# A change to a kernel

A Trainium2 kernel in raw Bass for eight cores. Each change is traced through the code before it is run; then its result is given, and at the end why.

## The inputs

From the reference program:

~~~python
kernel_name = 'mk_prb_d2_jaxref_r8_466ff4'
~~~

The reference program's inputs, by name, type and shape, before any split over the cores:

~~~text
L0_attn_u: float32 [2, 1024, 256]
L0_attn_W_in: float32 [256, 1288]
L0_attn_conv_w: float32 [768, 4]
L0_attn_conv_b: float32 [768]
L0_attn_dt_bias: float32 [8]
L0_attn_A_log: float32 [8]
L0_attn_D_param: float32 [8]
L0_attn_norm_w: float32 [512]
L0_attn_W_out: float32 [512, 256]
L0_ffn_w_gate_up: float32 [2048, 256]
L0_ffn_w_proj: float32 [256, 1024]
L1_attn_W_qkv: float32 [768, 256]
L1_attn_b_qkv: float32 [768]
L1_attn_W_out: float32 [256, 256]
L1_attn_b_out: float32 [256]
L1_ffn_weight: float32 [256, 256]
L1_ffn_bias: float32 [256]
L1_ffn_ln_gamma: float32 [256]
L1_ffn_ln_beta: float32 [256]
~~~

## The kernel

This version passes the check below. Parts that the changes do not touch are left out, as marked.

~~~python
from contextlib import ExitStack
import concourse.bass as bass
from concourse import mybir
F32 = mybir.dt.float32
BF16 = mybir.dt.bfloat16
F16 = mybir.dt.float16
ALU = mybir.AluOpType
ACT = mybir.ActivationFunctionType
AX = mybir.AxisListType
P = 128
B, L, D = 2, 1024, 256
NCORES = 8
KD = D // P
SPAN = 512
SPANS = L // SPAN
TT = SPAN // P
NT = L // P
DI, DS, NH, HD, TAPS = 512, 128, 8, 64, 4
CONV = DI + 2 * DS
NXC, NZ = CONV // P, DI // P
FH = 1024
NJ = FH // P
GROUP = 64
AH, AD = 16, 16
HG = 4
# ... lines 26 to 32 stand in the diff
SHARE = NCORES // B
QN = L // SHARE
QS = QN // SPANS
QB = P // SHARE
UNIT_TILES = [[[0], [1, 3], [2]], [[0], [1], [2], [3], [4], [5, 7], [6]]]
# ... lines 38 to 43 stand in the diff
def maximum_steps():
    def look(part, gr):
        return [("look", part, HG * gr + h) for h in range(HG)]
# ... lines 47 to 65 left out
        steps.extend(step for at, step in due if at == n)
# ... lines 67 to 96 left out
QK_COLS = [2 * QS, SPAN, SPAN]
# ... lines 98 to 119 left out
LAST_TILES = [range(0, 2), range(2, 3), range(3, TT)]
# ... lines 121 to 130 left out
def build(nc, u, W_in, conv_w, conv_b, dt_bias, A_log, D_param, norm_w, W_out0, w_gate_up, w_proj,
          W_qkv, b_qk, b_v, W_out1, b_out1, w_ffn, b_ffn, gamma, beta, own, unseen1, unseen2, out):
    with ExitStack() as ctx:
        def sb(name, shape, dt=F32):
# ... lines 135 to 141 stand in the diff
        wqkvT = sb("wqkvT", [P, KD, 3 * D])
        wo1T = sb("wo1T", [P, GROUPS, D])
        wfT = sb("wfT", [P, KD, D], BF16)
        identf = sb("identf", [P, P])
        identb = sb("identb", [P, P], BF16)
        upper = sb("upper", [P, P])
# ... lines 148 to 150 left out
        sums_of = sb("sums_of", [P, P])
# ... lines 152 to 166 stand in the diff
        gam = sb("gam", [P, KD])
        bet = sb("bet", [P, KD])
        x = sb("x", [P, NT, D])
        xn = sb("xn", [P, TT, D])
        xnT = sb("xnT", [P, KD, SPAN])
# ... lines 172 to 186 left out
        kst = [m.bitcast(BF16).rearrange("p (h t) -> p h t", h=AH) for m in (arena_a[:, 3072:7168], arena_b[:, 0:4096])]
# ... lines 188 to 193 left out
        xs = xs_mem[:, :].rearrange("p (i t) -> p i t", i=NXC)
# ... lines 195 to 204 left out
        h32 = sb("h32", [P, 3, SPAN])
        hsq = sb("hsq", [P, 2, SPAN])
        hacc = sb("hacc", [P, SPAN])
        btok, gm = arena_d[:, 0:128], arena_d[:, 128:256]
        xw, sdec = arena_d[:, 768:1280], arena_d[:, 1280:1792]
        state = arena_d[:, 1792:2816].rearrange("p (m e) -> p m e", m=2)
# ... lines 211 to 214 left out
        qst = [m.bitcast(BF16).rearrange("p (h q) -> p h q", h=AH) for m in (
            h32[:, 0:2, :].rearrange("p a b -> p (a b)"), arena_d[:, 0:1024])]
        yacc = sb("yacc", [P, SPAN])
        junk = [m.bitcast(BF16) for m in (hacc[:, :], h32[:, 2, :])]
        mx = sb("mx", [P, 3, AH])
# ... lines 220 to 226 stand in the diff
        veps = sb("veps", [P, NT])
        rstd = sb("rstd", [P, NT])
# ... lines 229 to 233 left out
        bank_g = ctx.enter_context(nc.psum_tensor("bank_g", [P, 512], F32))
# ... lines 235 to 242 stand in the diff
    sem = g.sem
# ... lines 244 to 261 left out
    ld_gu, ld_win, ld_conv, ld_small, ld_ffn = (
        [sem(f"ld_gu{i}") for i in range(pieces)], sem("ld_win"), sem("ld_conv"), sem("ld_small"), sem("ld_ffn"))
# ... lines 264 to 268 left out
    cleared, made, aexp_ready, nega_ready = sem("cleared"), sem("made"), sem("aexp_ready"), sem("nega_ready")
    first_stat, first_var, first_rstd, first_xn = sem("first_stat"), sem("first_var"), sem("first_rstd"), sem("first_xn")
    wo0_scaled, bo_joined, bv_wide, bv_full, bo_ready = (
# ... lines 272 to 285 stand in the diff
            sp.dma_start(dst, src).then_inc(ld_conv, 16)
        sp.dma_start(stage[2].rearrange("p (j d) -> p j d", d=D), g.w_proj.rearrange("(j p) d -> p j d", p=P)).then_inc(ld_gu[2], 16)
        sp.dma_start(st_f, g.w_ffn.rearrange("(k p) o -> p k o", p=P)).then_inc(ld_ffn, 16)
        for dst, src in (
            (g.wo0[:, :, :], g.W_out0.rearrange("(i p) n -> p i n", p=P)),
            (g.wqkvT[:, :, :], g.W_qkv.rearrange("(k p) n -> p k n", p=P)),
            (g.wo1T[:, :, :].rearrange("p g n -> p (g n)"), g.W_out1),
            (g.sel[:, :], g.own),
            (g.mask1[:, :], g.unseen1),
# ... lines 295 to 303 left out
        ):
            sp.dma_start(dst, src).then_inc(ld_small, 16)
    def small_loaded(engine):
        engine.wait_ge(ld_small, 16 * small_loads)
    def constants(pool):
# ... lines 309 to 315 stand in the diff
        pool.memset(ones, 1.0).then_inc(cleared, 1)
        pool.memset(g.raw[0][:, :, 0:3], 0.0).then_inc(cleared, 1)
        pool.wait_ge(cleared, cleared_count)
        for block, (base, step) in enumerate(((GROUP - 1, -1), (-GROUP, 1))):
            cols = slice(GROUP * block, GROUP * (block + 1))
            pool.affine_select(out=g.pairs[:, cols], in_=g.pairs[:, cols], compare_op=ALU.is_ge, fill=0.0, base=base,
                               pattern=[[0, GROUP]], channel_multiplier=step).then_inc(made, 1)
        pool.affine_select(out=g.identf[:, :], in_=g.identf[:, :], compare_op=ALU.not_equal, fill=1.0, base=0,
                           pattern=[[-1, P]], channel_multiplier=1).then_inc(made, 1)
        pool.affine_select(out=g.upper[:, :], in_=g.upper[:, :], compare_op=ALU.is_ge, fill=0.0, base=0,
                           pattern=[[1, P]], channel_multiplier=-1).then_inc(made, 1)
# ... lines 327 to 333 stand in the diff
        engine.wait_ge(made, made_count)
# ... lines 335 to 412 left out
        nc.vector.tensor_reduce(fsum, st_f, AX.XY, ALU.add, apply_absolute_value=True).then_inc(fsum_ready, 1)
# ... lines 414 to 441 left out
    cols = slice(TT * s, TT * (s + 1))
# ... lines 443 to 449 left out
def one_sequence(nc, m):
    g = type("Mem", (), m)
    sem = g.sem
    x_loaded, x_out = [sem("x_loaded0"), sem("x_loaded1")], sem("x_out")
    setup = setup_weights(nc, g)
    ln_stat, ln_var, ln_rstd, xn_ready = sem("ln_stat"), sem("ln_var"), sem("ln_rstd"), sem("xn_ready")
# ... lines 456 to 462 stand in the diff
        sem("conv_first"), sem("conv_tap"), sem("xs_ready"), sem("halo_ready"))
    decay_rel, decay_ready, edec_ready, wend_diff, wend_exp = (
        sem("decay_rel"), sem("decay_ready"), sem("edec_ready"), sem("wend_diff"), sem("wend_exp"))
    cdec_ready, over_chunk = sem("cdec_ready"), sem("over_chunk")
    x_turned, bg_ready, s_full, y_full = sem("x_turned"), sem("bg_ready"), sem("s_full"), sem("y_full")
    xdt_ready, bg_read, xw_ready, m_ready = (
        sem("xdt_ready"), sem("bg_read"), sem("xw_ready"), sem("m_ready"))
    sdec_ready, state_ready, yv_ready, yf_ready = sem("sdec_ready"), sem("state_ready"), sem("yv_ready"), sem("yf_ready")
    hhi_ready, hlo_ready = sem("hhi_ready"), sem("hlo_ready")
    hsq_ready, hacc_ready = sem("hsq_ready"), sem("hacc_ready")
# ... lines 473 to 480 stand in the diff
    q_loaded = [sem(f"q_loaded{s}") for s in range(SPANS)]
    k_loaded = [[sem(f"k_loaded{s}_{f}") for f in range(2)] for s in range(SPANS)]
    m_loaded = [sem(f"m_loaded{n}") for n in range(2 + GROUPS)]
    max_joined = sem("max_joined")
    st_full, exp_done, pv_done = sem("st_full"), sem("exp_done"), sem("pv_done")
    osb_ready, normalised = sem("osb_ready"), sem("normalised")
    bt_full, bt_read = sem("bt_full"), sem("bt_read")
# ... lines 488 to 504 left out
    def bank_of(tile):
        return mm[:, slot_of(place[tile]), :]
    def filled(engine, tile):
        engine.wait_ge(mm_full, place[tile] + 1)
    def evacuated(engine, tile):
        n = place[tile]
        engine.wait_ge(act_read if ring[n] == "act" else dve_read, reads(n, ring[n]))
    def ring_free(pe, tile):
        before = [n for n in range(place[tile]) if slot_of(n) == slot_of(place[tile])]
        if before:
            evacuated(pe, order[before[-1]])
# ... lines 516 to 520 left out
    def bank_t_read(engine, what, n):
        engine.wait_ge(bt_read, turns.index((what, n)) + 1)
# ... lines 523 to 526 left out
    def own_tokens(s):
        return g.xgf[:, s, :, :].rearrange("p k q -> p (k q)")
    def batch(n):
        return (0, range(AH // 2 * n, AH // 2 * (n + 1))) if n < 2 else (1, range(HG * (n - 2), HG * (n - 1)))
    def store_max(engine, n):
        T, heads = batch(n)
        bank_t_read(engine, "max", n)
        engine.dma_start(g.qst[T][KROWS:KROWS + MROWS, heads.start:heads.stop, :],
                         g.nm[0:MROWS * len(heads), n % 2, :]).then_inc(m_loaded[n], 16)
    xout = g.out.rearrange("(t p) d -> p t d", p=P)
    bank_t, bank_g, bank_y, bank_s, mm = g.bank_t, g.bank_g, g.bank_y, g.bank_s, g.mm
    score_banks = [bank_g, bank_y, mm[:, 2, :]]
    fin = [mm[:, 3, 0:D], mm[:, 0, 0:D]]
    layer0_done = ("mix", SPANS - 1, TT - 1)
    with nc.Block() as block:
        @block.sync
        def _(sp):
# ... lines 544 to 600 stand in the diff
            sp.dma_start(xout[:, 1, :], g.out_sb[:, 1, :]).then_inc(x_out, 16)
            sp.wait_ge(x_out, 16 * SPANS)
        @block.gpsimd
        def _(pool):
# ... lines 605 to 686 left out
            for f in range(TT):
                if f == 0:
                    pool.wait_ge(ln_rstd, 2 + len(LAST_TILES))
                pool.memset(g.kst[1][KROWS:KROWS + MROWS, HG * f:HG * (f + 1), :], 1.0).then_inc(stack_ones, 1)
            pool.wait_ge(stack_ones, 2 * TT)
            third_part(3)
            third_part(4)
            low_own(1)
            third_part(5)
            for n in range(1, 2 + GROUPS):
                store_max(pool, n)
        @block.scalar
        def _(act):
# ... lines 700 to 712 stand in the diff
                nc.scalar.activation(g.wend[:, 1, :], g.wend[:, 0, :], ACT.Exp).then_inc(wend_exp, 1)
                if c:
                    act.wait_ge(sdec_ready, c)
                nc.scalar.activation(g.wend[:, 2, :], g.bca[c % 2][:, :, P - 1], ACT.Exp).then_inc(over_chunk, 1)
            def decay_between(c):
# ... lines 718 to 723 stand in the diff
                nc.scalar.activation(g.edec[c % 2], g.bca[c % 2], ACT.Exp).then_inc(edec_ready, 1)
            def take_turned(s, k):
                tile = ("turn", s, k)
# ... lines 727 to 731 left out
                if k == KD - 1:
                    for kk in range(KD):
                        nc.scalar.copy(g.xhi[:, kk, :], bank_of(("turn", s, kk))).then_inc(act_read, 1)
            def take_dt(s):
                tile = ("dt", s, 0)
                filled(act, tile)
# ... lines 738 to 746 stand in the diff
                nc.scalar.activation(g.dtv[:, 1, :], g.dtv[:, 1, :], ACT.Ln, bias=1.0).then_inc(dt_act, 1)
# ... lines 748 to 785 left out
            def second_part(s, idx):
                qn = 3 * s + idx
                evacuated(act, ("k" if qn % 3 else "q", qn // 3, qn % 3))
                n, idx = QK_COLS[qn % 3], qn % 3
                nc.scalar.copy(qkp(g, idx, 1)[:, 0:n], g.hsq[:, qn % 2, 0:n]).then_inc(q2_ready, 1)
            def take_qk(s, idx):
# ... lines 792 to 798 stand in the diff
                                                    ACT.Identity, bias=g.bqk[:, f:f + 1])
                else:
                    last = nc.scalar.activation(qkp(g, idx, 0), bank_of(tile), ACT.Identity, bias=g.bqk[:, 1 + idx:2 + idx])
                last.then_inc(q1_ready, 1)
# ... lines 803 to 812 stand in the diff
            for k in range(KD):
# ... lines 814 to 830 left out
            for s in range(SPANS):
                decay_exponents(TT * s, range(NH))
# ... lines 833 to 838 stand in the diff
                        act.wait_ge(yf_ready, TT * s)
                    nc.scalar.activation(g.zs[:, i, :], bank_of(("z", s, i)), ACT.Silu).then_inc(act_read, 1)
# ... lines 841 to 864 left out
                for j in range(NJ):
# ... lines 866 to 873 left out
                    for i in range(2 * j, min(2 * j + 2, NXC)):
# ... lines 875 to 880 stand in the diff
                    if c:
# ... lines 882 to 925 left out
        def _(dve):
# ... lines 927 to 932 left out
            def low_turned(s):
                for k in range(KD):
# ... lines 935 to 949 stand in the diff
                dve.wait_ge(conv_first, cn + 1)
                if i == 0 and s:
                    nc.vector.tensor_copy(g.raw[1][:, :, 0:3], g.raw[0][:, :, SPAN:SPAN + 3]).then_inc(halo_ready, 1)
# ... lines 953 to 959 left out
            def convolve_pair(first):
# ... lines 961 to 964 left out
                for w in range(TAPS - 1):
                    for m, i in enumerate(pair):
                        if w:
                            dve.wait_ge(conv_tap, 3 * first + 2 * (w - 1) + m + 1)
                        nc.vector.scalar_tensor_tensor(
# ... lines 970 to 975 stand in the diff
                nc.vector.tensor_tensor(g.wend[:, 0, :], g.bca[c % 2][:, :, P - 1], g.dtok[:, c % TT, 0:NH],
# ... lines 977 to 991 left out
            def gate_output(c):
# ... lines 993 to 996 left out
                for i in range(NZ):
                    nc.vector.scalar_tensor_tensor(
                        out=g.yv[:, i, :], in0=g.xs[:, i, P * cc:P * (cc + 1)], scalar=g.dpar[:, i:i + 1],
                        in1=bank_y[:, P * i:P * (i + 1)], op0=ALU.mult, op1=ALU.add).then_inc(yv_ready, 1)
                dve.wait_ge(yv_ready, NZ * (c + 1))
                if s and cc == 0:
                    filled(dve, ("mix", s - 1, TT - 1))
# ... lines 1004 to 1009 stand in the diff
                    nc.vector.tensor_tensor(g.sdec[:, :].rearrange("p (h e) -> p h e", h=NH),
                                            g.state[:, (c - 1) % 2, :].rearrange("p (h e) -> p h e", h=NH),
                                            g.wend[:, 2, :].unsqueeze(2).broadcast_to(wide_h), ALU.mult).then_inc(sdec_ready, 1)
# ... lines 1013 to 1017 left out
            def third_part(qn):
                n, idx = QK_COLS[qn % 3], qn % 3
# ... lines 1020 to 1114 left out
            work = {"turn": lambda s, _: low_turned(s), "dt": lambda s, _: step_sizes(s), "conv": convolve,
                    "turnq": lambda s, _: low_own(s), "k": split_qk, "q": split_qk,
                    "third": lambda s, i: third_part(3 * s + i), "look": maximum, "split": split_first,
                    "max": lambda _, n: take_max(n), "proj": add_projected}
            def by_token(s):
# ... lines 1120 to 1129 stand in the diff
            setup.to_bf16_early(dve, 0)
            setup.to_bf16_early(dve, 1)
# ... lines 1132 to 1152 left out
            for s in range(SPANS):
# ... lines 1154 to 1163 left out
                def steps_times_x(c):
                    cc = c % TT
                    dve.wait_ge(x_turned, c + 1)
                    if c >= 2:
                        dve.wait_ge(y_full, c - 1)
                    nc.vector.tensor_tensor(g.xdt[c % 2].rearrange("p (h e) -> p h e", h=NH),
# ... lines 1170 to 1175 stand in the diff
                        dve.wait_ge(s_full, c)
                    nc.vector.tensor_tensor(g.xw[:, :].rearrange("p (h e) -> p h e", h=NH),
                                            g.xdt[c % 2].rearrange("p (h e) -> p h e", h=NH),
                                            g.wend[:, 1, :].unsqueeze(2).broadcast_to(wide_h), ALU.mult).then_inc(xw_ready, 1)
                def mask_and_decay(c):
                    dve.wait_ge(decay_ready, c + 1)
                    dve.wait_ge(bg_read, 2 * (c + 1))
                    nc.vector.tensor_tensor(g.decay[c % 2], g.decay[c % 2],
                                            g.gm[:, :].unsqueeze(1).broadcast_to([P, NH, P]), ALU.mult).then_inc(m_ready, 1)
# ... lines 1185 to 1206 stand in the diff
                        else:
# ... lines 1208 to 1226 left out
                for cc in range(TT):
# ... lines 1228 to 1233 left out
                    if cc:
                        decay_rows(c)
                        mask_and_decay(c)
# ... lines 1237 to 1247 stand in the diff
                        state_rows(c + 1)
# ... lines 1249 to 1317 left out
        def _(pe):
            def turn(out, src):
                rows = src.shape[0]
                return nc.tensor.transpose(out, src, g.identf[0:rows, 0:rows])
# ... lines 1322 to 1331 left out
            def project(tile, c0, cols):
                ring_free(pe, tile)
                pe.wait_ge(xnT_ready, KD * (tile[1] + 1))
                for k in range(KD):
# ... lines 1336 to 1341 stand in the diff
                    for k in range(KD):
                        for part in (g.xhi, g.xlo):
                            last = nc.tensor.matmul(bank_of(tile), g.wguT[:, k, col:col + P], part[:, k, :],
                                                    start=(k == 0 and part is g.xhi), stop=(k == KD - 1 and part is g.xlo))
                    last.then_inc(mm_full, 1)
            def project_hidden(s, i):
                tile, cols = ("proj", s, i), slice(P * i, P * (i + 1))
# ... lines 1349 to 1385 left out
            def mix(s, i):
# ... lines 1387 to 1396 left out
                last.then_inc(mm_full, 1)
# ... lines 1398 to 1406 stand in the diff
                    pe.wait_ge(hss_var, SPANS)
                    pe.wait_ge(bg_read, 2 * NT)
                    pe.wait_ge(yv_ready, NZ * NT)
# ... lines 1410 to 1416 left out
            def turn_max(n):
                rows = MROWS * len(batch(n)[1])
                bank_t_free(pe, "max", n)
                pe.wait_ge(m_split, 4 * (n + 1))
                nc.tensor.transpose(bank_t[:, :].bitcast(BF16)[0:rows, 0:P], g.mparts[:, n % 2, 0:rows],
# ... lines 1422 to 1428 stand in the diff
                    "v": lambda _, t: value_tile(t), "max": lambda _, n: turn_max(n)}
            def sum_partitions(acc, at, done):
# ... lines 1431 to 1434 left out
            setup.group_sums(pe, 0)
# ... lines 1436 to 1452 stand in the diff
                cols = slice(P * cc, P * (cc + 1))
                pe.wait_ge(xs_ready, NXC * (s + 1))
                if c:
                    pe.wait_ge(xdt_ready, c)
# ... lines 1457 to 1463 stand in the diff
                    pe.wait_ge(yss_var, 1)
                if cc == 2:
                    pe.wait_ge(hacc_ready, NJ * (s + 1))
# ... lines 1467 to 1473 stand in the diff
                if i == 0:
# ... lines 1475 to 1480 left out
            for s in range(SPANS):
# ... lines 1482 to 1495 left out
                for cc in range(TT):
                    c, cols = TT * s + cc, slice(P * cc, P * (cc + 1))
# ... lines 1498 to 1508 stand in the diff
                        for kind, span, i in FILLERS[s][cc][1]:
# ... lines 1510 to 1515 left out
                    for h in range(NH):
                        i, half = divmod(h, 2)
                        dst = bank_y[HD * half:HD * (half + 1), P * i:P * (i + 1)]
# ... lines 1519 to 1528 left out
                if s == 0:
                    for i in range(TT):
# ... lines 1531 to 1537 stand in the diff
            for kind, span, i in AFTER_NORM:
# ... lines 1539 to 1545 left out
            def scores_less_max(n):
                T, gr, tiles = UNITS[n]
# ... lines 1548 to 1558 left out
                at, diagonal = 0, []
                for kt in tiles:
                    q0, nq = queries(T, kt)
                    for h in range(HG):
# ... lines 1563 to 1569 stand in the diff
                    at += nq
                for at in diagonal:
# ... lines 1572 to 1575 left out
            def values(n):
                T, gr, tiles = UNITS[n]
# ... lines 1578 to 1625 left out
def qkp(g, slot, part):
    v = g.arena_a[:, 0:3072].bitcast(BF16)
    at = (3 * slot + part) * SPAN
    return v[:, at:at + SPAN]
def xn_of(g, s):
    return g.xnT if s == 0 else g.xparts[:, :].bitcast(F32).rearrange("p (k t) -> p k t", k=KD)
def kernel(L0_attn_u, L0_attn_W_in, L0_attn_conv_w, L0_attn_conv_b, L0_attn_dt_bias, L0_attn_A_log,
# ... lines 1633 to 1639 left out
    def by_partition(v):
        return _np.asarray(v).reshape(-1, P).T
    def by_head(v):
# ... lines 1643 to 1662 stand in the diff
        "w_ffn": _np.asarray(L1_ffn_weight).T,
# ... lines 1664 to 1688 left out
~~~

## The check

Each version is built for the chip and then run in the instruction-level simulator with its race detector on. The run must end, and the outputs must be finite and agree with the reference within bounds. A version can fail by a data race, a semaphore race, a deadlock, NaN or inf, wrong values, a read of memory that it has not written, or a refusal by the build. The simulator fills memory that was never written with NaN and refuses most reads of bytes that still belong to an earlier tile.

## Change 1, to the kernel above

~~~diff
--- before.py
+++ after.py
@@ -26,7 +26,6 @@
 GROUPS = AH // HG
 VW = 32
 BLOCKS = [(0, 2), (1, 1), (2, 0), (0, 1), (1, 0), (0, 0)]
-RUNS = [(0, 3), (3, 2), (5, 1)]
 KROWS = len(BLOCKS) * AD
 MROWS = 3
 NEG = -1.0e30
@@ -38,6 +37,8 @@
 UNITS = [(T, gr, tiles) for T in range(SPANS) for gr in range(GROUPS) for tiles in UNIT_TILES[T]]
 CLOSES = [n for n, unit in enumerate(UNITS) if n + 1 == len(UNITS) or UNITS[n + 1][:2] != unit[:2]]
 NPROB = 6
+def q_place(head):
+    return 2 * (head % (AH // 2)) + head // (AH // 2)
 def queries(T, kt):
     first = QB * (kt % TT) if kt // TT == T else 0
     return first, QS - first
@@ -135,7 +136,7 @@
             return ctx.enter_context(nc.sbuf_tensor(name, shape, dt))
         def sem(name):
             return ctx.enter_context(nc.semaphore(name))
-        win = sb("win", [P, KD, 2 * DI + 2 * DS + NH])
+        win = sb("win", [P, KD, 2 * DI + 2 * DS + VW])
         wguT = sb("wguT", [P, KD, 2 * FH], BF16)
         wpT = sb("wpT", [P, NJ, D], BF16)
         wo0 = sb("wo0", [P, NZ, D])
@@ -152,15 +153,15 @@
         ones1 = sb("ones1", [P, 1])
         pairs = sb("pairs", [P, P], BF16)
         fstat = sb("fstat", [P, 3])
-        astat = sb("astat", [NH, 2])
+        astat = sb("astat", [P, 2])
         mhalf = sb("mhalf", [P, NT])
-        restart = sb("restart", [NH, SPAN])
+        all_ones = sb("all_ones", [P, P])
         cw = sb("cw", [P, NXC, TAPS])
         cb = sb("cb", [P, NXC])
         nw = sb("nw", [P, NZ])
         dpar = sb("dpar", [P, NZ])
-        dtb = sb("dtb", [NH, 1])
-        nega = sb("nega", [NH, 1])
+        dtb = sb("dtb", [P, 1])
+        nega = sb("nega", [P, 1])
         bqk = sb("bqk", [P, 4])
         bv = sb("bv", [P, GROUPS])
         bo = sb("bo", [P, D])
@@ -220,7 +221,7 @@
         nm = sb("nm", [MROWS * AH, 2, P], BF16)
         mrest = sb("mrest", [P, 2, AH])
         mparts = sb("mparts", [P, 2, MROWS * AH], BF16)
-        dtv = h32[0:NH, :, :]
+        dtv = h32[:, :, 0:P]
         dtok = sb("dtok", [P, TT, 2 * NH])
         stats = sb("stats", [P, NT, 6])
         mv = sb("mv", [P, NT, 2])
@@ -235,8 +236,6 @@
         bank_y = ctx.enter_context(nc.psum_tensor("bank_y", [P, 512], F32))
         bank_s = ctx.enter_context(nc.psum_tensor("bank_s", [P, 512], F32))
         acum_d = nc.dram_tensor("acum_d", [NT, NH * P], F32).ap()
-        k_d = nc.dram_tensor("k_d", [AH, 3 * AD, L], BF16).ap()
-        q_d = nc.dram_tensor("q_d", [AH, 3 * AD, QN], BF16).ap()
         body = locals()
         one_sequence(nc, body)
 def setup_weights(nc, g):
@@ -272,14 +271,14 @@
         sem("wo0_scaled"), sem("bo_joined"), sem("bv_wide"), sem("bv_full"), sem("bo_ready"))
     first_x = g.x[:, 0:TT, :]
     conv_loads, small_loads = 4, 14
-    cleared_count, made_count = 9, 7
+    cleared_count, made_count = 10, 6
     def load(sp, x_loaded):
         gu = g.w_gate_up.rearrange("(k p) h -> k p h", p=P)
         xin = g.u.rearrange("(t p) d -> p t d", p=P)
         sp.dma_start(g.x[:, 0:TT, :], xin[:, 0:TT, :]).then_inc(x_loaded[0], 16)
         sp.dma_start(stage[0], gu[0]).then_inc(ld_gu[0], 16)
         sp.dma_start(stage[1], gu[1]).then_inc(ld_gu[1], 16)
-        sp.dma_start(g.win[:, :, :], g.W_in.rearrange("(k p) n -> p k n", p=P)).then_inc(ld_win, 16)
+        sp.dma_start(g.win[:, :, 0:2 * DI + 2 * DS + NH], g.W_in.rearrange("(k p) n -> p k n", p=P)).then_inc(ld_win, 16)
         sp.dma_start(g.x[:, TT:2 * TT, :], xin[:, TT:2 * TT, :]).then_inc(x_loaded[1], 16)
         for dst, src in ((g.cw[:, :, :].rearrange("p i w -> p (i w)"), g.conv_w), (g.cb[:, :], g.conv_b),
                          (g.dtb[:, :], g.dt_bias), (alog, g.A_log)):
@@ -309,7 +308,8 @@
         pool.memset(g.identf[:, :], 0.0).then_inc(cleared, 1)
         pool.memset(g.pairs[:, :], 1.0).then_inc(cleared, 1)
         pool.memset(g.upper[:, :], 1.0).then_inc(cleared, 1)
-        pool.memset(g.restart[:, :], 1.0).then_inc(cleared, 1)
+        pool.memset(g.win[:, :, 2 * DI + 2 * DS + NH:], 0.0).then_inc(cleared, 1)
+        pool.memset(g.all_ones[:, :], 1.0).then_inc(cleared, 1)
         pool.memset(g.sums_of[:, :], 0.0).then_inc(cleared, 1)
         pool.memset(g.ones1[:, :], 1.0).then_inc(cleared, 1)
         pool.memset(g.mhalf[:, :], -0.5).then_inc(cleared, 1)
@@ -327,7 +327,6 @@
         by_head = g.sums_of[:, :].rearrange("p (h r) -> p h r", h=HG)
         pool.affine_select(out=by_head, in_=by_head, compare_op=ALU.not_equal, fill=1.0, base=-AD,
                            pattern=[[-VW, HG], [0, VW]], channel_multiplier=1).then_inc(made, 1)
-        pool.memset(g.restart[:, :].rearrange("h (c t) -> h c t", t=P)[:, :, 0:1], 0.0).then_inc(made, 1)
         pool.wait_ge(made, made_count - 1)
         nc.gpsimd.tensor_copy(g.identb[:, :], g.identf[:, :]).then_inc(made, 1)
     def constants_made(engine):
@@ -456,7 +455,8 @@
     mm_full = sem("mm_full")
     act_read, dve_read = sem("act_read"), sem("dve_read")
     xnT_ready, xlo_ready = sem("xnT_ready"), sem("xlo_ready")
-    dt_act, dt_ready, acum_ready, acum_stored = sem("dt_act"), sem("dt_ready"), sem("acum_ready"), sem("acum_stored")
+    dt_act, dt_ready, acum_ready = sem("dt_act"), sem("dt_ready"), sem("acum_ready")
+    acum_stored = [sem(f"acum_stored{cc}") for cc in range(TT)]
     bca_loaded = [sem("bca_loaded0"), sem("bca_loaded1")]
     dtok_turned, dtok_ready = sem("dtok_turned"), sem("dtok_ready")
     conv_first, conv_tap, xs_ready, halo_ready = (
@@ -473,8 +473,7 @@
     ysq_ready, ysq2_ready, yacc_ready = sem("ysq_ready"), sem("ysq2_ready"), sem("yacc_ready")
     hss_full, hss_var, hss_rstd = sem("hss_full"), sem("hss_var"), sem("hss_rstd")
     yss_full, yss_var, yss_rstd = sem("yss_full"), sem("yss_var"), sem("yss_rstd")
-    q1_ready, q2_ready, q3_ready, qk_stored = (
-        sem("q1_ready"), sem("q2_ready"), sem("q3_ready"), [sem(f"qk_stored{k}") for k in range(3)])
+    q1_ready, q2_ready, q3_ready = sem("q1_ready"), sem("q2_ready"), sem("q3_ready")
     v_const, v_full, v_read = sem("v_const"), sem("v_full"), sem("v_read")
     xqT_ready, xgf_ready, xghi_ready, xglo_ready = sem("xqT_ready"), sem("xgf_ready"), sem("xghi_ready"), sem("xglo_ready")
     stack_ones = sem("stack_ones")
@@ -544,57 +543,55 @@
             setup.load(sp, x_loaded)
             for s in range(SPANS):
                 sp.wait_ge(acum_ready, s + 1)
-                sp.dma_start(g.acum_d[TT * s:TT * (s + 1), :].rearrange("c (h t) -> h c t", h=NH),
-                             g.dtv[:, 1, :].rearrange("h (c t) -> h c t", t=P)).then_inc(acum_stored, 16)
-                sp.wait_ge(acum_stored, 16 * (s + 1))
+                for cc in range(TT):
+                    sp.dma_start(g.acum_d[TT * s + cc, :].rearrange("(h t) -> h t", h=NH),
+                                 g.dtv[VW * cc:VW * cc + NH, 1, :]).then_inc(acum_stored[cc], 16)
                 for cc in range(TT):
                     c = TT * s + cc
+                    sp.wait_ge(acum_stored[cc], 16 * (s + 1))
                     if c >= 2:
-                        sp.wait_ge(edec_ready, c - 1)
+                        sp.wait_ge(edec_ready, c - 2)
                         sp.wait_ge(decay_ready, c - 1)
                         sp.wait_ge(wend_diff, c - 1)
                         sp.wait_ge(over_chunk, c - 1)
                     sp.dma_start(g.bca[c % 2].rearrange("p h t -> p (h t)"), g.acum_d[c, :].partition_broadcast(P)).then_inc(
                         bca_loaded[c % 2], 16)
-            def load_rows(dst, src, cols, heads, loaded, from_end):
-                for first, count in RUNS:
-                    rows = slice(AD * (3 - count), 3 * AD) if from_end else slice(0, AD * count)
-                    sp.dma_start(dst[AD * first:AD * (first + count), heads, :],
-                                 src[heads, rows, cols].rearrange("h a t -> a h t")).then_inc(loaded, 16)
-            def load_q(s):
+            part_ready = (q1_ready, q2_ready, q3_ready)
+            def stack_q(s):
+                for part in range(3):
+                    sp.wait_ge(part_ready[part], 3 * s + 1)
+                    for block, (of_q, _) in enumerate(BLOCKS):
+                        if of_q == part:
+                            sp.dma_start(g.qst[s][AD * block:AD * (block + 1), :, :],
+                                         qkp(g, 0, part)[:, 0:2 * QS]).then_inc(q_loaded[s], 16)
+            def stack_k(s, f):
+                for part in range(3):
+                    sp.wait_ge(part_ready[part], 3 * s + f + 2)
+                    for block, (_, of_k) in enumerate(BLOCKS):
+                        if of_k == part:
+                            sp.dma_start(g.kst[s][AD * block:AD * (block + 1), AH // 2 * f:AH // 2 * (f + 1), :],
+                                         qkp(g, 1 + f, part)).then_inc(k_loaded[s][f], 16)
+            def store_max(n):
+                T, heads = batch(n)
+                bank_t_read(sp, "max", n)
+                places = slice(q_place(heads.start), q_place(heads.stop - 1) + 1, 2)
+                sp.dma_start(g.qst[T][KROWS:KROWS + MROWS, places, :],
+                             g.nm[0:MROWS * len(heads), n % 2, :]).then_inc(m_loaded[n], 16)
+            for s in range(SPANS):
                 if s:
                     evacuated(sp, layer0_done)
-                sp.wait_ge(qk_stored[0], 16 * 6 * (s + 1))
-                load_rows(g.qst[s], g.q_d, slice(QS * s, QS * (s + 1)), slice(0, AH), q_loaded[s], False)
-            def load_k(s, f):
-                sp.wait_ge(qk_stored[1 + f], 16 * 3 * (s + 1))
-                load_rows(g.kst[s], g.k_d, slice(SPAN * s, SPAN * (s + 1)), slice(AH // 2 * f, AH // 2 * (f + 1)),
-                          k_loaded[s][f], True)
-            def store_qk(s, idx):
-                k_cols, q_cols = slice(SPAN * s, SPAN * (s + 1)), slice(QS * s, QS * (s + 1))
-                for part, ready in enumerate((q1_ready, q2_ready, q3_ready)):
-                    sp.wait_ge(ready, 3 * s + idx + 1)
-                    if idx:
-                        sp.dma_start(g.k_d[AH // 2 * (idx - 1):AH // 2 * idx, AD * (2 - part):AD * (3 - part), k_cols],
-                                     qkp(g, idx, part)).then_inc(qk_stored[idx], 16)
-                    else:
-                        for f in range(2):
-                            sp.dma_start(g.q_d[AH // 2 * f:AH // 2 * (f + 1), AD * part:AD * (part + 1), q_cols],
-                                         qkp(g, idx, part)[:, QS * f:QS * (f + 1)]).then_inc(qk_stored[idx], 16)
-            for s in range(SPANS):
-                store_qk(s, 0)
-                store_qk(s, 1)
-                if s == 0:
+                else:
                     sp.wait_ge(xs_ready, NXC * SPANS)
                     sp.wait_ge(hsq_ready, (NJ - 1) * SPANS)
                     sp.wait_ge(hhi_ready, NJ * SPANS)
                     sp.wait_ge(hlo_ready, NJ * SPANS)
-                load_q(s)
+                stack_q(s)
                 if s:
-                    store_max(sp, 0)
-                load_k(s, 0)
-                store_qk(s, 2)
-                load_k(s, 1)
+                    store_max(0)
+                stack_k(s, 0)
+                stack_k(s, 1)
+            for n in range(1, 2 + GROUPS):
+                store_max(n)
             sp.wait_ge(fin_ready, 1)
             sp.dma_start(xout[:, 0, :], g.out_sb[:, 0, :]).then_inc(x_out, 16)
             sp.wait_ge(fin_ready, 2)
@@ -700,13 +697,15 @@
             def decay_exponents(c, heads):
                 cc, s = c % TT, c // TT
                 act.wait_ge(bca_loaded[c % 2], 16 * (c // 2 + 1))
-                act.wait_ge(dtok_ready, 2 * (s + 1))
+                act.wait_ge(dtok_ready, s + 1)
                 if c >= 2:
                     act.wait_ge(y_full, c - 1)
                 for h in heads:
                     nc.scalar.activation(g.decay[c % 2][:, h, :], g.bca[c % 2][:, h, :], ACT.Relu, scale=-1.0,
                                          bias=g.dtok[:, cc, h:h + 1]).then_inc(decay_rel, 1)
             def decay_to_end(c):
+                if c == NT - 1:
+                    return
                 act.wait_ge(wend_diff, c + 1)
                 if c:
                     act.wait_ge(xw_ready, c)
@@ -718,6 +717,8 @@
                 act.wait_ge(decay_rel, NH * (c + 1))
                 nc.scalar.activation(g.decay[c % 2], g.decay[c % 2], ACT.Exp, scale=-1.0).then_inc(decay_ready, 1)
             def decay_from_start(c):
+                if c == 0:
+                    return
                 act.wait_ge(bca_loaded[c % 2], 16 * (c // 2 + 1))
                 if c >= 2:
                     act.wait_ge(y_full, c - 1)
@@ -738,9 +739,8 @@
                 if s:
                     act.wait_ge(hacc_ready, NJ * s)
                     act.wait_ge(hlo_ready, NJ * s)
-                nc.scalar.activation(g.dtv[:, 0, :], bank_of(tile)[0:NH, :], ACT.Identity, bias=g.dtb[:, 0:1]).then_inc(act_read, 1)
-                evacuated(act, tile)
-                nc.scalar.activation(g.dtv[:, 1, :], g.dtv[:, 0, :], ACT.Abs).then_inc(dt_act, 1)
+                nc.scalar.activation(g.dtv[:, 1, :], bank_of(tile)[:, 0:P], ACT.Abs, bias=g.dtb[:, 0:1]).then_inc(dt_act, 1)
+                nc.scalar.activation(g.dtv[:, 0, :], bank_of(tile)[:, 0:P], ACT.Relu, bias=g.dtb[:, 0:1]).then_inc(act_read, 1)
                 act.wait_ge(dt_act, 3 * s + 1)
                 nc.scalar.activation(g.dtv[:, 1, :], g.dtv[:, 1, :], ACT.Exp, scale=-1.0).then_inc(dt_act, 1)
                 act.wait_ge(dt_act, 3 * s + 2)
@@ -792,7 +792,7 @@
                 tile, qn, n = ("k" if idx else "q", s, idx), 3 * s + idx, QK_COLS[idx]
                 filled(act, tile)
                 if s:
-                    act.wait_ge(qk_stored[idx], 16 * (3 if idx else 6) * s)
+                    act.wait_ge(k_loaded[0][idx - 1] if idx else q_loaded[0], 16 * len(BLOCKS))
                 if idx == 0:
                     for f in range(2):
                         last = nc.scalar.activation(qkp(g, idx, 0)[:, QS * f:QS * (f + 1)], bank_of(tile)[:, QS * f:QS * (f + 1)],
@@ -803,10 +803,15 @@
             take = {"turn": take_turned, "dt": lambda s, _: take_dt(s), "conv": take_conv,
                     "turn1": take_turned1, "own": take_own_tokens, "turnq": take_own, "k": take_qk, "q": take_qk, "second": second_part,
                     "v": lambda _, t: take_values(t)}
+            def load_exponentials():
+                nc.scalar.preload_act_table_set("natural_log_exp_and_others")
+            def load_silu():
+                nc.scalar.preload_act_table_set("silu_and_others")
             def fill_in(steps):
                 for kind, span, i in steps:
                     if kind in take:
                         take[kind](span, i)
+            load_exponentials()
             setup.sizes(act, 0)
             setup.signs(act, 0)
             setup.means(act, 0)
@@ -833,6 +838,7 @@
                 decay_to_end(TT * s)
                 decay_from_start(TT * s)
                 decay_between(TT * s)
+                load_silu()
                 for i in range(NZ):
                     filled(act, ("z", s, i))
                     if s:
@@ -875,6 +881,7 @@
                         take_xs(i)
                     decay_exponents(TT * s + 1, [j])
                 high_part(NJ - 1)
+                load_exponentials()
                 square(NJ - 1)
                 def output_squares(c):
                     act.wait_ge(yf_ready, c + 1)
@@ -935,15 +942,13 @@
                     evacuated(dve, ("turn", s, k))
                     nc.vector.tensor_tensor(g.xlo[:, k, :], g.xnT[:, k, :], g.xhi[:, k, :], ALU.subtract).then_inc(xlo_ready, 1)
             def step_sizes(s):
-                dve.wait_ge(dt_act, 3 * s + 1)
-                nc.vector.tensor_scalar(g.dtv[:, 0, :], g.dtv[:, 0, :], 0.0, None, ALU.max).then_inc(dt_ready, 1)
-                dve.wait_ge(dt_ready, 3 * s + 1)
+                evacuated(dve, ("dt", s, 0))
                 dve.wait_ge(dt_act, 3 * s + 3)
                 nc.vector.tensor_tensor(g.dtv[:, 2, :], g.dtv[:, 0, :], g.dtv[:, 1, :], ALU.add).then_inc(dt_ready, 1)
-                dve.wait_ge(dt_ready, 3 * s + 2)
+                dve.wait_ge(dt_ready, 2 * s + 1)
                 nc.vector.tensor_scalar(g.dtv[:, 0, :], g.dtv[:, 2, :], g.nega[:, 0:1], None, ALU.mult).then_inc(dt_ready, 1)
-                dve.wait_ge(dt_ready, 3 * s + 3)
-                nc.vector.tensor_tensor_scan(g.dtv[:, 1, :], g.restart[:, :], g.dtv[:, 0, :], 0.0, ALU.mult, ALU.add).then_inc(acum_ready, 1)
+                dve.wait_ge(dt_ready, 2 * s + 2)
+                nc.vector.tensor_tensor_scan(g.dtv[:, 1, :], g.all_ones[:, :], g.dtv[:, 0, :], 0.0, ALU.mult, ALU.add).then_inc(acum_ready, 1)
             def convolve(s, i):
                 cn = NXC * s + i
                 evacuated(dve, ("conv", s, i))
@@ -970,6 +975,8 @@
                             out=g.cv[:, i, :], in0=g.raw[0][:, i, w:w + SPAN], scalar=g.cw[:, i, w:w + 1],
                             in1=g.cv[:, i, :], op0=ALU.mult, op1=ALU.add).then_inc(conv_tap, 1)
             def end_decay(c):
+                if c == NT - 1:
+                    return
                 dve.wait_ge(bca_loaded[c % 2], 16 * (c // 2 + 1))
                 if c:
                     dve.wait_ge(wend_exp, c)
@@ -1004,6 +1011,8 @@
                 nc.vector.tensor_tensor(g.yf[:, :, P * cc:P * (cc + 1)], g.yv[:, :, :],
                                         g.zs[:, :, P * cc:P * (cc + 1)], ALU.mult).then_inc(yf_ready, 1)
             def decay_state(c):
+                if c == NT - 1:
+                    return
                 dve.wait_ge(over_chunk, c + 1)
                 if c:
                     dve.wait_ge(state_ready, c)
@@ -1120,10 +1129,10 @@
                 dve.wait_ge(dtok_turned, s + 1)
                 if s:
                     dve.wait_ge(decay_rel, NH * TT * s)
-                turned = bank_g[:, 0:TT * 2 * NH].rearrange("p (c a) -> p c a", a=2 * NH)
-                nc.vector.tensor_copy(g.dtok[:, :, 0:NH], turned[:, :, 0:NH]).then_inc(dtok_ready, 1)
-                nc.vector.tensor_copy(g.dtok[:, :, NH:2 * NH], turned[:, :, NH:2 * NH]).then_inc(dtok_ready, 1)
-                dve.wait_ge(dtok_ready, 2 * (s + 1))
+                turned = bank_g[:, 0:2 * P].rearrange("p (a c r) -> p a c r", a=2, c=TT)
+                nc.vector.tensor_copy(g.dtok[:, :, :].rearrange("p c (a h) -> p a c h", a=2),
+                                      turned[:, :, :, 0:NH]).then_inc(dtok_ready, 1)
+                dve.wait_ge(dtok_ready, s + 1)
                 end_decay(TT * s)
             setup.first_norm_stats(dve, x_loaded)
             setup.first_norm(dve)
@@ -1170,6 +1179,8 @@
                                             bank_t[:, :].rearrange("p (h e) -> p h e", h=NH),
                                             g.dtok[:, cc, NH:2 * NH].unsqueeze(2).broadcast_to(wide_h), ALU.mult).then_inc(xdt_ready, 1)
                 def state_rows(c):
+                    if c == NT - 1:
+                        return
                     dve.wait_ge(wend_exp, c + 1)
                     dve.wait_ge(xdt_ready, c + 1)
                     if c:
@@ -1185,22 +1196,25 @@
                 def decay_rows(c):
                     cc = c % TT
                     dve.wait_ge(xs_ready, NXC * (c // TT + 1))
-                    dve.wait_ge(edec_ready, c + 1)
+                    dve.wait_ge(edec_ready, c)
                     cT = g.xs[:, NXC - 1, P * cc:P * (cc + 1)].unsqueeze(1).broadcast_to([P, NH, P])
                     nc.vector.tensor_tensor(g.edec[c % 2], g.edec[c % 2], cT, ALU.mult).then_inc(cdec_ready, 1)
                 def keys_of_state(c):
                     dve.wait_ge(bg_ready, c + 1)
                     if c:
                         dve.wait_ge(m_ready, c)
-                    nc.vector.tensor_copy(g.btok[:, :], bank_g[:, 0:P]).then_inc(bg_read, 1)
-                    nc.vector.tensor_tensor(g.gm[:, :], bank_g[:, P:2 * P], g.upper[:, :], ALU.mult).then_inc(bg_read, 1)
+                    if c < NT - 1:
+                        nc.vector.tensor_copy(g.btok[:, :], bank_g[:, 0:P]).then_inc(bg_read, 1)
+                    nc.vector.tensor_tensor(g.gm[:, :], bank_g[:, P:2 * P], g.upper[:, :], ALU.mult).then_inc(
+                        bg_read, 1 if c < NT - 1 else 2)
                 for j in range(NJ):
                     hn = NJ * s + j
                     evacuated(dve, ("gate", s, j))
                     filled(dve, ("up", s, j))
                     if j == 0:
                         dve.wait_ge(dtok_turned, s + 1)
-                        dve.wait_ge(acum_stored, 16 * (s + 1))
+                        for stored in acum_stored:
+                            dve.wait_ge(stored, 16 * (s + 1))
                     if hn >= 3:
                         if (hn - 3) % NJ:
                             dve.wait_ge(hsq_ready, (NJ - 1) * ((hn - 3) // NJ) + (hn - 3) % NJ)
@@ -1237,11 +1251,12 @@
                         gate_output(c - 1)
                     for kind, span, i in FILLER_WORK[s][cc][0]:
                         work[kind](span, i)
-                    dve.wait_ge(s_full, c + 1)
-                    dve.wait_ge(sdec_ready, c + 1)
-                    if c >= 2:
-                        dve.wait_ge(y_full, c - 1)
-                    nc.vector.tensor_tensor(g.state[:, c % 2, :], g.sdec[:, :], bank_s[:, :], ALU.add).then_inc(state_ready, 1)
+                    if c < NT - 1:
+                        dve.wait_ge(s_full, c + 1)
+                        dve.wait_ge(sdec_ready, c + 1)
+                        if c >= 2:
+                            dve.wait_ge(y_full, c - 1)
+                        nc.vector.tensor_tensor(g.state[:, c % 2, :], g.sdec[:, :], bank_s[:, :], ALU.add).then_inc(state_ready, 1)
                     if cc + 1 < TT:
                         decay_state(c + 1)
                         steps_times_x(c + 1)
@@ -1336,6 +1351,15 @@
                     last = nc.tensor.matmul(bank_of(tile)[0:cols, :], g.win[:, k, c0:c0 + cols], g.xnT[:, k, :],
                                             start=(k == 0), stop=(k == KD - 1))
                 last.then_inc(mm_full, 1)
+            def project_steps(s, _):
+                tile, c0 = ("dt", s, 0), 2 * DI + 2 * DS
+                ring_free(pe, tile)
+                pe.wait_ge(xnT_ready, KD * (s + 1))
+                for k in range(KD):
+                    for cc in range(TT):
+                        last = nc.tensor.matmul(bank_of(tile)[VW * cc:VW * (cc + 1), 0:P], g.win[:, k, c0:c0 + VW],
+                                                g.xnT[:, k, P * cc:P * (cc + 1)], start=(k == 0), stop=(k == KD - 1))
+                last.then_inc(mm_full, 1)
             def swiglu(s, j):
                 for tile, col in ((("gate", s, j), P * j), (("up", s, j), FH + P * j)):
                     ring_free(pe, tile)
@@ -1398,9 +1422,9 @@
             def scores_for_max(part, h):
                 tile, T, s = ("look", part, h), min(part, 1), part // 2
                 ring_free(pe, tile)
-                pe.wait_ge(q_loaded[T], 16 * len(RUNS))
-                pe.wait_ge(k_loaded[s][h // (AH // 2)], 16 * len(RUNS))
-                nc.tensor.matmul(bank_of(tile), g.qst[T][0:KROWS, h, :], g.kst[s][0:KROWS, h, :],
+                pe.wait_ge(q_loaded[T], 16 * len(BLOCKS))
+                pe.wait_ge(k_loaded[s][h // (AH // 2)], 16 * len(BLOCKS))
+                nc.tensor.matmul(bank_of(tile), g.qst[T][0:KROWS, q_place(h), :], g.kst[s][0:KROWS, h, :],
                                  start=True, stop=True).then_inc(mm_full, 1)
             def value_tile(t):
                 if t == 0:
@@ -1422,7 +1446,7 @@
                                     g.identb[:, :]).then_inc(bt_full, 1)
             fill = {"turn": lambda s, k: turn_tokens(("turn", s, k), 0),
                     "turn1": lambda s, k: turn_tokens(("turn1", s, k), 1 + s),
-                    "dt": lambda s, _: project(("dt", s, 0), 2 * DI + 2 * DS, NH),
+                    "dt": project_steps,
                     "conv": lambda s, i: project(("conv", s, i), DI + P * i, P),
                     "own": pick_own, "turnq": turn_own, "k": project_qk, "q": project_qk, "look": scores_for_max,
                     "proj": project_hidden, "mix": mix,
@@ -1436,17 +1460,15 @@
             for k in range(KD):
                 turn_tokens(("turn", 0, k), None)
             pe.wait_ge(setup.ld_win, 16)
-            project(("dt", 0, 0), 2 * DI + 2 * DS, NH)
+            project_steps(0, 0)
             def turn_steps(s):
                 pe.wait_ge(acum_ready, s + 1)
                 if s:
                     pe.wait_ge(bg_read, 2 * TT * s)
                 else:
                     pe.wait_ge(setup.scale_ready, 4 * setup.pieces)
-                for cc in range(TT):
-                    for half, row in ((0, 1), (NH, 2)):
-                        at = cc * 2 * NH + half
-                        last = turn(bank_g[:, at:at + NH], g.dtv[:, row, P * cc:P * (cc + 1)])
+                for a, row in enumerate((1, 2)):
+                    last = turn(bank_g[:, P * a:P * (a + 1)], g.dtv[:, row, :])
                 last.then_inc(dtok_turned, 1)
             def turn_chunk(c):
                 s, cc = divmod(c, TT)
@@ -1457,7 +1479,7 @@
                 for i in range(NZ):
                     last = turn(bank_t[:, P * i:P * (i + 1)], g.xs[:, i, cols])
                 last.then_inc(x_turned, 1)
-                pe.wait_ge(dtok_ready, 2 * (s + 1))
+                pe.wait_ge(dtok_ready, s + 1)
                 if c:
                     pe.wait_ge(bg_read, 2 * c)
                 if c == TT:
@@ -1467,7 +1489,8 @@
                     sum_partitions(g.hacc, HSUM, hss_full)
                 if cc == 3:
                     pe.wait_ge(hss_var, s + 1)
-                turn(bank_g[:, 0:P], g.xs[:, NZ, cols])
+                if c < NT - 1:
+                    turn(bank_g[:, 0:P], g.xs[:, NZ, cols])
                 nc.tensor.matmul(bank_g[:, P:2 * P], g.xs[:, NZ, cols], g.xs[:, NZ + 1, cols],
                                  start=True, stop=True).then_inc(bg_ready, 1)
             for i in range(NXC):
@@ -1498,11 +1521,12 @@
                     for kind, span, i in FILLERS[s][cc][0]:
                         if kind in fill:
                             fill[kind](span, i)
-                    pe.wait_ge(xw_ready, c + 1)
-                    pe.wait_ge(bg_read, 2 * c + 1)
                     if c:
                         pe.wait_ge(state_ready, c)
-                    nc.tensor.matmul(bank_s[:, :], g.btok[:, :], g.xw[:, :], start=True, stop=True).then_inc(s_full, 1)
+                    if c < NT - 1:
+                        pe.wait_ge(xw_ready, c + 1)
+                        pe.wait_ge(bg_read, 2 * c + 1)
+                        nc.tensor.matmul(bank_s[:, :], g.btok[:, :], g.xw[:, :], start=True, stop=True).then_inc(s_full, 1)
                     if cc + 1 < TT:
                         turn_chunk(c + 1)
                     if cc + 1 < TT:
@@ -1531,7 +1555,7 @@
                         mix(0, i)
                         if i == 1:
                             pe.wait_ge(yacc_ready, TT)
-                            pe.wait_ge(dtok_ready, 4)
+                            pe.wait_ge(dtok_ready, 2)
                             sum_partitions(g.yacc, YSUM, yss_full)
             for t in range(TT):
                 value_tile(t)
@@ -1563,7 +1587,7 @@
                         head = HG * gr + h
                         last = nc.tensor.matmul(by_head[:, h, at:at + nq],
                                                 g.kst[kt // TT][0:KROWS + MROWS, head, P * (kt % TT):P * (kt % TT + 1)],
-                                                g.qst[T][0:KROWS + MROWS, head, q0:QS], start=(kt == tiles[0] and h == 0),
+                                                g.qst[T][0:KROWS + MROWS, q_place(head), q0:QS], start=(kt == tiles[0] and h == 0),
                                                 stop=(kt == tiles[-1] and h == HG - 1 and kt // TT < T))
                     if kt // TT == T:
                         diagonal.append(at)
@@ -1643,20 +1667,27 @@
         wide = _np.zeros((HG, VW, GROUPS, v.shape[1]), v.dtype)
         wide[:, :AD] = v.reshape(GROUPS, HG, AD, -1).transpose(1, 2, 0, 3)
         return wide
+    def by_chunk_head(v):
+        wide = _np.zeros((TT, VW), _np.asarray(v).dtype)
+        wide[:, :NH] = v
+        return wide.reshape(P, 1)
+    def row_by_row(v):
+        return _np.asarray(v).reshape(-1, AH // 2, AD).transpose(0, 2, 1).reshape(-1)
+    to_rows = _np.concatenate([row_by_row(_np.arange(2 * D)), _np.arange(2 * D, 3 * D)])
     laid = {
         "u": L0_attn_u,
         "W_in": L0_attn_W_in,
         "conv_w": _np.asarray(L0_attn_conv_w).reshape(NXC, P, TAPS).transpose(1, 0, 2).reshape(P, NXC * TAPS),
         "conv_b": by_partition(L0_attn_conv_b),
-        "dt_bias": _np.asarray(L0_attn_dt_bias).reshape(NH, 1),
-        "A_log": _np.asarray(L0_attn_A_log).reshape(NH, 1),
+        "dt_bias": by_chunk_head(L0_attn_dt_bias),
+        "A_log": by_chunk_head(L0_attn_A_log),
         "D_param": by_partition(_np.repeat(_np.asarray(L0_attn_D_param), HD)),
         "norm_w": by_partition(L0_attn_norm_w),
         "W_out0": L0_attn_W_out,
         "w_gate_up": _np.asarray(L0_ffn_w_gate_up).T,
         "w_proj": _np.asarray(L0_ffn_w_proj).T,
-        "W_qkv": _np.asarray(L1_attn_W_qkv).T,
-        "b_qk": by_partition(L1_attn_b_qkv[:2 * D]),
+        "W_qkv": _np.asarray(L1_attn_W_qkv)[to_rows].T,
+        "b_qk": by_partition(row_by_row(L1_attn_b_qkv[:2 * D])),
         "b_v": by_head(_np.asarray(L1_attn_b_qkv)[2 * D:, None]).reshape(P, GROUPS),
         "W_out1": by_head(_np.asarray(L1_attn_W_out).T).reshape(P, GROUPS * D),
         "b_out1": L1_attn_b_out,
~~~

### Trace

Step 1. Hunks in the diff's order, no judgement.
- RUNS goes; `q_place(head)` arrives.
- `win` widens to 1312 columns; `astat`, `dtb`, `nega` get 128 partitions; `restart` becomes `all_ones`; `dtv` becomes `h32[:, :, 0:P]`.
- `k_d`, `q_d` go.
- `cleared_count` 10, `made_count` 6; partial load of `win`; memsets of its pad and of `all_ones`.
- `acum_stored` becomes four semaphores; `qk_stored` goes.
- The sync block stacks q and k from SBUF to SBUF, defines its own `store_max(n)` and loops n from 1 to 5.
- ScalarE: skips for chunks 0 and 7, new `take_dt`, new waits in `take_qk`, table preloads.
- VectorE: `step_sizes`, skips at chunk 7, one `dtok` copy, `bg_read` by 2.
- PE: `project_steps`, permuted `qst` index, two full transposes, skipped state matmul.
- Host: permuted rows of W_qkv and b_qk, padded dt_bias and A_log.

Step 2. Constant counts. `cleared` gets ones, raw, identf, pairs, upper, win pad, all_ones, sums_of, ones1, mhalf: 10. `made` gets two selects of pairs, identf, upper, by_head: 5, which meets `made_count - 1`; identb is the sixth. Does PE see the zero pad of `win`? The pad is cleared before `pool.wait_ge(cleared, cleared_count)`, and identf, used by the first transposes, is finished after that wait. The order follows if PE calls `constants_made`, whose call is in left-out lines. The DMA writes columns 0 to 1287, the memset 1288 to 1311; they are disjoint.

Step 3. `project_steps`: k=0, cc=0..3 write bank rows 0:32, 32:64, 64:96, 96:128, columns 0:128, with start; k=1 adds. The zero region is bank x quadrant (the Trainium skill, "PSUM — Partial Sum Buffer"), so each start clears only its own quadrant. Output starts 0/32/64/96 are legal. All 128 rows are written, pad rows with 0.

Step 4. `take_dt`: Abs writes dtv row 1, Relu writes row 0 and increments `act_read`. Abs reads the bank without that increment, but ScalarE is a strict FIFO, and Relu is later. `dt_act` reaches 3s+1, 3s+2, 3s+3. In `step_sizes`, `evacuated` covers row 0 and 3s+3 covers row 1; `dt_ready` counts 2 per span, with waits 2s+1 and 2s+2. Each quadrant holds one chunk, so a scan multiplied by 1.0 from 0.0 restarts per chunk. Pad rows hold ln 2 times -1, finite.

Step 5. Storing and reloading. cc=2, s=1: rows 64:72 go to `acum_d[6]`, and `acum_stored[2]` reaches 32 before the load of c=6. VectorE reuses h32 only after all four. `edec_ready` is now c after chunk c: at c=2 the wait is 0, and chunk 0 has no such reader; at c=7 the wait 5 covers chunk 5's read. `wend_diff` and `over_chunk` at c=7 need 6, and 7 arrive.

Step 6. `turn_steps`: two 128x128 transposes fill `bank_g` columns 0:256. In the copy, a=0 is row 1 (sum), a=1 is row 2 (dt), c is the chunk, r<8 the head; `dtok[:, c, 8a+h]` matches. `dtok_ready` is s+1, and the late PE wait is 2. `turn_chunk` waits for it before overwriting `bank_g`.

Step 7. Chunk 7. `state_ready` ends at 7, and PE waits for 7. `bg_read` ends at 14+2=16, which meets `2 * NT`. `xw_ready` at c=7 had also implied `xdt_ready` 8; does the y matmul still have xdt? Its waits stand in left-out lines. A wait on `m_ready` 8 would cover it, since `steps_times_x(7)` precedes `mask_and_decay(7)` on the FIFO VectorE. No fault is shown there.

Step 8. Stacking. After the row permutation, partition 8a+h' holds head 8f+h', element a. For q, flat source order is a, h', f, query; destination place is 2h'+f, equal to `q_place(8f+h')`. For k, the destination is a, h', token. Both agree. Each q or k target gets 6 DMAs, matching 16*6=96. `take_qk` at s=1 waits on the copies of s=0; those wait only on layer 0 work and on parts of s=0, so no cycle appears in printed lines.

Step 9. The maxima. The new sync function writes `g.qst[T][KROWS:KROWS + MROWS, places, :]`. n=0 gives places 0,2,..,14; n=1 gives 1,3,..,15; n=2 gives 0,2,4,6 of T=1. The scores read `q_place(head)`, which fits. Who else writes these rows? The outer `store_max(engine, n)` in `one_sequence` is not in the diff, and it writes `heads.start:heads.stop`, unpermuted. Its caller is in the GpSimd block: `for n in range(1, 2 + GROUPS):` / `store_max(pool, n)`. Those lines are numbered 696 and 697; one hunk ends before line 605 and the next starts at 700, so they remain. The local definition shadows the name only inside the sync block.

Step 10. Run both for n=1. SP waits for `bt_read` of ("max", 1), then writes qst[0] rows 96:99, places 1,3,..,15. Pool waits for the same `bt_read`, then writes rows 96:99, places 8..15. Places 9, 11, 13, 15 are written by both, with different heads: place 9 gets head 12 from SP and head 9 from Pool. No wait joins the two DMAs; SP and Pool both wait for the same `bt_read`. Places 8, 10, 12, 14 were also written by SP's n=0. The skill page "DMA: Bandwidth & Descriptors" gives only the completion semaphore as an order between DMAs. This is an unordered write against write in SBUF.

Step 11. The same pair both increment `m_loaded[1]` by 16, so the total is 32 and a wait for 16 can be met by either. That is a semaphore race too, and the result would hold wrong maxima. For n=2, SP writes 0,2,4,6 of T=1 and Pool 0..3: overlap at 0 and 2. The collisions repeat.

Step 12. Weighing. The doubled store occurs on every schedule, once layer 1's maxima begin. The overlapping writes are met when the second DMA touches qst, before a consumer's wait on `m_loaded` matters or any output is compared. A data race ranks first, the doubled increment of `m_loaded` second, wrong values third. Everything before that point traces clean in the printed lines. The forecast is a data race on the maximum rows of `qst`.

Verdict before the run: it fails with a data race (chance of passing: 4 in 100).

### Result

The version failed with a data race.

~~~text
RaceCondition: Single-core race (core 0)
WRITE(h32) without proper synchronization with prior op READ(h32) which is PE instruction #681, but this WRITE is only synchronized with PE instructions through #680. The current op is SDMA packets on SWDGE queue 0 (qPoolDynamic) engines 0,1,2 (#0 on engine 0).
Prior Instruction I-3138 :  PE Matmult wait:S[exp_done]>=1 out=[dt.float32@bank_g_set:[[512, 128], [1, 128]]] in=[dt.bfloat16@h32_set+1024:[[3072, 99], [1, 128]], dt.bfloat16@arena_a_set+8192:[[18504, 99], [1, 128]]] start_tensor_calc=True stop_tensor_calc=False tile_size=(128, 128) tile_position=(0, 0) 
Current Instruction I-370 :  PL DMACopy wait:S[bt_read]>=2 out=[dt.bfloat16@h32_set+295936:[[3072, 3], [128, 8], [1, 128]]] in=[dt.bfloat16@nm_set+128:[[256, 24], [1, 1], [1, 128]]] queue=qPoolDynamic mode=Copy oob_is_err=True cce_op=AluOpType.bypass single_packet=False ant_dge_precooked=False  update:S[m_loaded1]+=16
~~~

## Trying a fix

Steps 9 and 10 found this Pool store: `wait:S[bt_read]>=2`, `m_loaded1`, `h32_set+295936` are n=1, row 96, places 8 to 15. PE #681 reads `h32_set+1024`, head 4 at place 8. SP's permuted stores must remain the only ones, so Pool's loop goes.

~~~diff
--- before.py
+++ after.py
@@ -691,6 +691,4 @@
             low_own(1)
             third_part(5)
-            for n in range(1, 2 + GROUPS):
-                store_max(pool, n)
         @block.scalar
         def _(act):
~~~

SP alone then stores each batch, to places matching `q_place`, and each `m_loaded[n]` gains 16 once. For n=1 only odd places are written, while PE's head 4 stays at place 8. SP waits for `q3_ready` 6 before n=1, and Pool likewise stored after `third_part(5)`, so no new cycle appears. Risks are a fault hidden in left-out lines and a detector that treats interleaved places as overlapping. Chance of passing: 83 in 100.

The patched version passed the check.

The pass confirms that SP's stores alone satisfy the check, and neither a deadlock nor a report on the interleaved places appeared; the patched version was not run on a chip. The patch cures the fault and adds no order. It gives up no part of the change: batches 1 to 5, which Pool's loop had also stored, are still stored by SP. The outer `store_max(engine, n)` has no printed caller left and still writes unpermuted places, so it could be deleted too.

## Why change 1 failed

The message gives the rule: a write needs order after a prior read of its bytes, and Pool waits for nothing that PE does after reading. Before the change, queries sat at their head index, so Pool's store for n=1 touched only heads 8 to 15, disjoint from the scores of batch 0. The permutation removed that separation. A chip could be harmed: if Pool's write lands before the read, place 8 holds head 8's maximum in place of head 4's.

The trace in hindsight. The forecast was right. Step 9 decided it: the leftover Pool call with unpermuted places.

Step 10 paired Pool's store with SP's stores; the reported pair is Pool's write against a PE read. The message does not report the write against write pair. The overlap at places 9, 11, 13 and 15 recounts correctly, but Step 10 is false in "with different heads" for place 15: `q_place(15)` is 15, so both engines write head 15 there. The heads differ at places 9, 11 and 13.

Step 12 is false in "before a consumer's wait on `m_loaded` matters": the reported prior access is a consumer, the score matmul I-3138.

Step 11's doubled increment of `m_loaded[1]` is not reported, and its waits are left out; the patched version removes it together with the Pool store, so the runs do not test it separately. Steps 2 and 7 rested on left-out lines, and the patched version keeps what both examined.

To carry over. When a change moves a store to another engine or permutes the layout it writes, look in every engine's block for a surviving call to the old function. Recompute its places in the new layout against each reader's index.
